# A change to a kernel

A Trainium2 kernel in raw Bass for eight cores. Each change is traced through the code before it is run; then its result is given, and at the end why.

## The inputs

From the reference program:

~~~python
kernel_name = 'mk_hybrid_d1_jaxref_1024_4c5985'
~~~

The reference program's inputs, by name, type and shape, before any split over the cores:

~~~text
L0_attn_a_x: float32 [8, 2048, 1024]
L0_attn_a_w_in: float32 [3072, 1024]
L0_attn_a_b_in: float32 [3072]
L0_attn_a_w_out: float32 [1024, 1024]
L0_attn_a_b_out: float32 [1024]
L0_attn_b_ln_g: float32 [1024]
L0_attn_b_ln_b: float32 [1024]
L0_attn_b_Wq: float32 [1024, 1024]
L0_attn_b_Wkv: float32 [1024, 128]
L0_attn_b_null_kv: float32 [2, 64]
L0_attn_b_null_attn_bias: float32 [16]
L0_attn_b_pb_w0: float32 [1, 1024]
L0_attn_b_pb_b0: float32 [1024]
L0_attn_b_pb_ln0_g: float32 [1024]
L0_attn_b_pb_ln0_b: float32 [1024]
L0_attn_b_pb_w1: float32 [1024, 1024]
L0_attn_b_pb_b1: float32 [1024]
L0_attn_b_pb_ln1_g: float32 [1024]
L0_attn_b_pb_ln1_b: float32 [1024]
L0_attn_b_pb_w2: float32 [1024, 16]
L0_attn_b_pb_b2: float32 [16]
L0_attn_b_Wo: float32 [1024, 1024]
L0_attn_b_out_ln_g: float32 [1024]
L0_attn_b_out_ln_b: float32 [1024]
L0_ffn_gate_W: float32 [1024, 8]
L0_ffn_W1: float32 [8, 1024, 512]
L0_ffn_b1: float32 [8, 512]
L0_ffn_W2: float32 [8, 512, 1024]
L0_ffn_b2: float32 [8, 1024]
L0_ffn_Ws1: float32 [1024, 512]
L0_ffn_bs1: float32 [512]
L0_ffn_Ws2: float32 [512, 1024]
L0_ffn_bs2: float32 [1024]
L0_ffn_route_scale: float32 []
~~~

## The kernel

This version passes the check below. Parts that the changes do not touch are left out, as marked.

~~~python
import contextlib
import numpy as np
import concourse.bass as bass
import concourse.mybir as mybir
from concourse.bass_utils import run_bass_kernel_spmd
F32 = mybir.dt.float32
BF16 = mybir.dt.bfloat16
AF = mybir.ActivationFunctionType
Alu = mybir.AluOpType
AX = mybir.AxisListType.X
NCORES = 8
L = 2048
D = 1024
NLT = 16
NHEAD = 16
DH = 64
# ... lines 17 to 22 stand in the diff
    nc = bass.Bass("TRN2", target_bir_lowering=False)
    def din(name, shape, dtype=F32):
        return nc.dram_tensor(name, shape, dtype, kind="ExternalInput").ap()
    X = din("x", [L, D])
# ... lines 27 to 29 left out
    BoutR = din("b_out_row", [1, D])
# ... lines 31 to 61 left out
    PbB2 = din("pb_b2c", [16, 1])
    PbW0T = din("pb_w0T", [128, 8])
    B0R = din("pb_b0_row", [1, D])
# ... lines 65 to 72 stand in the diff
    WinT_b = dscr("winT_b", [24, 128, 8, 128]).ap()
    WoutT_b = dscr("woutT_b", [8, 128, 1024]).ap()
    W1_b = dscr("w1_b", [8, 128, 4, 8, 128]).ap()
# ... lines 76 to 83 stand in the diff
    stack = contextlib.ExitStack()
    sm = {n: stack.enter_context(nc.semaphore(n)) for n in (
        "a_exp", "a_oproj", "a_pj", "a_pjm", "a_qk", "a_ratio", "a_recip",
# ... lines 87 to 89 left out
        "b_proj", "b_qev", "b_qk", "b_rb", "b_rec", "b_res",
        "b_rstd", "b_sumsq", "b_var", "b_vev", "b_vlog",
        "b_vmm", "b_vones", "b_vrev", "b_wscaled", "c_ones", "c_rs",
# ... lines 93 to 100 stand in the diff
        "ln_trans", "p_center", "p_l0", "p_l1",
        "p_l1_ev", "p_l2", "p_lnst",
        "p_act", "p_dve", "p_pe", "d_aw",
        "p_mask", "p_max", "p_mlog", "p_mrstd", "p_norm", "p_post",
        "p_silu0", "p_silu1", "p_sq", "p_stat", "p_tbl", "p_texp", "p_zero",
        "d_prow",
    )}
    for n in (
        "d_w1", "d_w2", "d_xs",
    ):
        sm[n] = [stack.enter_context(nc.semaphore(f"{n}{i}"))
                 for i in range(3)]
    for n in ("d_ys", "d_yg"):
        sm[n] = [stack.enter_context(nc.semaphore(f"{n}{i}"))
                 for i in range(4)]
    sm["d_x"] = [stack.enter_context(nc.semaphore(f"d_x{i}"))
                 for i in range(4)]
    sm["d_win"] = [stack.enter_context(nc.semaphore(f"d_win{i}"))
                   for i in range(6)]
    sm["d_eb"] = [stack.enter_context(nc.semaphore(f"d_eb{i}r"))
                  for i in range(4)]
    def sbuf(name, shape, dtype):
        return stack.enter_context(nc.sbuf_tensor(name, shape, dtype))
    stream = sbuf("stream", [128, NLT, 1024], F32)
    xnT = sbuf("xnT", [128, 8, 2048], BF16)
    arA = sbuf("arA", [128, 24576], BF16)
    arB = sbuf("arB", [128, 8192], BF16)
    arC = sbuf("arC", [128, 10240], BF16)
    arD = sbuf("arD", [128, 6144], BF16)
# ... lines 130 to 158 left out
        "p (a b) -> p a b", b=4)
    Sa = sbuf("Sa", [128, 2, 64], F32)
    Ra = sbuf("Ra", [128, 2, 64], F32)
# ... lines 162 to 172 stand in the diff
    psB = psB_h.ap()
    psA_bf = psA_h.ap().bitcast(BF16)
    psB_bf = psB_h.ap().bitcast(BF16)
    def cb(ar, off, shape):
        v = ar.ap()[:, off:off + int(np.prod(shape))]
        if len(shape) > 1:
            names = " ".join(f"d{i}" for i in range(len(shape)))
            v = v.rearrange(f"p ({names}) -> p {names}",
                            **{f"d{i}": s for i, s in enumerate(shape)})
        return v
    def cf(ar, off, shape):
        v = ar.ap().bitcast(F32)[:, off // 2:off // 2 + int(np.prod(shape))]
        if len(shape) > 1:
            names = " ".join(f"d{i}" for i in range(len(shape)))
            v = v.rearrange(f"p ({names}) -> p {names}",
                            **{f"d{i}": s for i, s in enumerate(shape)})
        return v
# ... lines 190 to 215 left out
    wring = cb(arC, 0, [6, 8, 128])
    esum = [cf(arC, 6144, [1024]), xn_tok.ap().rearrange(
        "p a c -> p (a c)").bitcast(F32)]
    escr = cb(arD, 0, [1024])
    RhT = cb(arD, 1024, [2, 128])[0:32, :, :]
    hsel = cb(arD, 1280, [16, 128])[0:32, :, :]
    boutR = cb(arD, 3328, [1024])[0:1, :]
    xtok = cb(arA, 0, [16, 1024])
    hsh = cb(arA, 16384, [2, 4, 512])
    ws1 = cb(arB, 0, [4, 8, 128])
# ... lines 226 to 232 stand in the diff
    ysb = cf(arA, 16384, [4, 1024])
    yg = [cf(arD, 0, [1024]), cf(arD, 2048, [1024]), cf(arD, 4096, [1024]),
          cf(arC, 6144, [1024])]
    xnTf = xnT.ap().rearrange("p a c -> p (a c)")
    w1r = [arC.ap()[:, 0:4096], xnTf[:, 0:4096], xnTf[:, 4096:8192]]
    w2r = [arC.ap()[:, 4096:8192], xnTf[:, 8192:12288], xnTf[:, 12288:16384]]
# ... lines 239 to 244 stand in the diff
    rs16 = [cf(arD, 5376 + 32 * i, [16]) for i in range(8)]
    rs8 = [cf(arD, 5632 + 16 * i, [8]) for i in range(3)]
    rcmp8 = cf(arD, 5680, [8, 8])
    rte = cf(arD, 5808, [NTILE])
# ... lines 249 to 254 stand in the diff
    ywork = cf(arD, 0, [1024])
    optT = xnT
    wq = cb(arB, 0, [8, 1024])
    wores = cb(arB, 0, [8, 1024])
    wkk = cb(arC, 0, [8, 128])
    wv = cb(arC, 1024, [8, 64])
    outg_b = cb(arC, 0, [1024])
    outb_b = cb(arC, 1024, [1024])
    kT = cb(arC, 2048, [2048])
    vA = cb(arC, 4096, [16, 128])
    ering = cb(arC, 6144, [3, 2, 512])
# ... lines 266 to 337 left out
    FFN_LN = (1, 3)
    def slot_loads(f, j):
        return f * ((NTILE - j % 3 + 2) // 3) + j // 3 + 1
    def ys_loads(f, i, q=0):
        return f * ((2 * NTILE - i + 3) // 4) + q // 4
    def ln_stats(v, st, lt):
        pa, g = lt % 2, (st - 1) * 16 + lt
        v.bn_stats(bnst[:, 2 * pa, :], stream[:, lt, 0:512])
        v.bn_stats(bnst[:, 2 * pa + 1, :],
                   stream[:, lt, 512:1024]).then_inc(sm["ln_stats"], 1)
# ... lines 348 to 351 left out
    def ln_rstd(a, st, lt):
        pa, g = lt % 2, (st - 1) * 16 + lt
        a.wait_ge(sm["ln_aggr"], g + 1)
        if g >= 2:
            a.wait_ge(sm["ln_norm"], g + 15)
        a.activation(lnscr[:, 4 * pa + 2:4 * pa + 3],
                     lnscr[:, 4 * pa + 1:4 * pa + 2], AF.Ln,
                     bias=eps2b[:] if st == 2 else epsb[:],
                     scale=1.00001 if st == 2 else 1.0
                     ).then_inc(sm["ln_log"], 1)
        a.wait_ge(sm["ln_log"], g + 1)
        a.activation(lnscr[:, 4 * pa + 3:4 * pa + 4],
                     lnscr[:, 4 * pa + 2:4 * pa + 3], AF.Exp,
                     scale=-0.5).then_inc(sm["ln_rstd"], 1)
# ... lines 366 to 369 left out
    def ln_norm(v, st, lt):
        pa, g = lt % 2, (st - 1) * 16 + lt
        v.wait_ge(sm["ln_rstd"], g + 1)
        v.tensor_scalar(xrow(st, lt), stream[:, lt, :],
# ... lines 374 to 376 left out
                        ).then_inc(sm["ln_norm"], 1)
    def ln_transpose(t, st, lt):
        base = 2048 + (lt % 2) * 1024
        t.wait_ge(sm["ln_norm"], st * 16 + lt + 1)
# ... lines 381 to 393 left out
        for i, lt in enumerate(lts):
# ... lines 395 to 398 left out
    def sync_prog(e):
        for dst, src in [(w0T, PbW0T), (posc, PosC),
# ... lines 401 to 406 left out
                         (routef[:], RouteF)]:
            e.dma_start(dst, src).then_inc(sm["d_const"], 16)
        e.wait_ge(sm["p_zero"], 1)
        e.wait_ge(sm["p_dve"], 11)
        for r in range(3):
# ... lines 412 to 429 stand in the diff
            e.dma_start(ebv(g, 0, n),
                        bass.AP(TBLh, (g % 8) * 2 * TW,
# ... lines 432 to 465 stand in the diff
        e.wait_ge(sm["p_zero"], 1)
        for r, src in enumerate([PbW0, B0R, OnesR]):
            e.dma_start(wrow[32 * r:32 * r + 1, :], src
                        ).then_inc(sm["d_cast"], 16)
        for dst, src in [(pbw2[:], PbW2t),
                         (ident[:], Ident), (gatesb[:], GateW),
                         (lnbTb[:], LnB), (nkz, NulKZ), (vnul, VNulP),
                         (flip, Flip), (routeb[:], RouteB)]:
# ... lines 474 to 489 left out
    def gpsimd_attn_a(e):
        e.wait_ge(sm["p_tbl"], 4)
# ... lines 492 to 494 left out
        for j in range(24):
# ... lines 496 to 502 left out
            if j == 11:
                for d_, s_ in [(W1_b, W1t), (Ws1_b, Ws1t), (W2_b, W2t),
                               (Ws2_b, Ws2t)]:
                    e.dma_start(d_, s_).then_inc(sm["d_ffn_cast"], 16)
    def gpsimd_ffn(e, f):
        e.wait_ge(sm["a_res" if f == 0 else "b_res"], 32 if f == 0 else 16)
# ... lines 509 to 550 stand in the diff
                    ).then_inc(sm["d_wq"], 16)
        e.wait_ge(sm["f_w2"], 2 * NTILE)
        e.dma_start(wkk, Wkkt).then_inc(sm["d_wkv"], 16)
        e.dma_start(wv, Wvt).then_inc(sm["d_wkv"], 16)
    def gpsimd_attn_b(e):
# ... lines 556 to 560 left out
        e.dma_start(outg_b, OutLnG.broadcast_to([128, D])
# ... lines 562 to 589 left out
        for lt in range(12, 16):
# ... lines 591 to 596 left out
    def tensor_pos_l0(e, rc, fcs):
        if rc > 1:
            e.wait_ge(sm["p_tbl"], rc - 1)
# ... lines 600 to 643 left out
    def tensor_attn_a(e):
        def job(kind, p, i):
# ... lines 646 to 672 left out
            mm.then_inc(sm["a_pjm"], 1)
        e.wait_ge(sm["ln_copy"], 16)
        e.wait_ge(sm["p_tbl"], 4)
# ... lines 676 to 678 left out
        for v in range(256):
# ... lines 680 to 684 left out
            for mc in range(2):
                for h in range(2):
                    hs = slice(64 * h, 64 * h + 64)
                    mm = e.matmul(abank(2 * v + h)[:, ts(mc, 512)],
# ... lines 689 to 691 left out
                    if mc == 1:
                        mm.then_inc(sm["a_qk"], 1)
# ... lines 694 to 698 left out
        for lt in range(NLT):
            if lt % 4 == 0:
                e.wait_ge(sm["a_pj"], A_INDEX[("spread", 7, lt // 4)] + 1)
            for dc in range(2):
# ... lines 703 to 706 left out
                for pp in range(0 if lt >= 12 else 7, 8):
                    mm = e.matmul(ps, vT[:, pp, ts(lt)],
# ... lines 709 to 711 left out
                if lt >= 12:
                    mm = e.matmul(ps, ones1[:], boutR[0:1, ts(dc, 512)],
                                  start=False, stop=True)
                mm.then_inc(sm["a_oproj"], 1)
    def tensor_ffn(e, f):
        st = FFN_LN[f]
        def gate(lt):
            e.wait_ge(sm["ln_copy"], st * 16 + lt + 1)
            for k in range(8):
                mm = e.matmul(psB[:, ts(lt, 8)], xnT[:, k, ts(lt)],
                              gatesb[:, k, :], start=(k == 0), stop=(k == 7))
            mm.then_inc(sm["f_gl"], 1)
        def shared1(lc):
            for m in range(4):
                if lc > 0:
                    e.wait_ge(sm["f_sgelu"], f * 16 + lc * 4 - 3 + m)
                for k in range(8):
                    mm = e.matmul(psA[:, ts(m, 512)], ws1[:, m, k, :],
                                  xnT[:, k, ts(lc, 512)],
                                  start=(k == 0), stop=(k == 7))
                mm.then_inc(sm["f_sw1"], 1)
        def shared2(lc):
            e.wait_ge(sm["f_sgelu"], f * 16 + lc * 4 + 4)
            for lt in range(4 * lc, 4 * lc + 4):
                if lt >= 2:
                    e.wait_ge(sm["f_sres"], f * 16 + lt - 1)
                for dc in range(2):
# ... lines 739 to 742 left out
                                 ws2[:, hc, ts(dc, 512)],
                                 start=(hc == 0), stop=False)
                    mm = e.matmul(o, g_extT[:, ts(lt)], b2e[:, ts(dc, 512)],
# ... lines 746 to 752 stand in the diff
                o = 2048 + a * 1024
                for k in range(8):
                    mm = e.transpose(psA_bf[:, o + k * 128:o + k * 128 + 128],
                                     xs[:, j % 3, a, ts(k)], ident[:])
                mm.then_inc(sm["f_t"], 1)
        def first(j):
            e.wait_ge(sm["d_w1"][j % 3], slot_loads(f, j) * 16)
            e.wait_ge(sm["f_xt"], 2 * (f * NTILE + j) + 2)
            for m in range(4):
                if j >= 1:
                    e.wait_ge(sm["f_gelu"],
                              4 * (f * NTILE + j - 1) + (m | 1) + 1)
                for k in range(8):
                    o = m * 1024 + k * 128
                    mm = e.matmul(psA[:, ts(m, 256)],
                                  w1r[j % 3][:, o:o + 128], xT[:, j % 2, k, :],
                                  start=(k == 0), stop=(k == 7))
                mm.then_inc(sm["f_w1"], 1)
        def second(j):
            e.wait_ge(sm["d_w2"][j % 3], slot_loads(f, j) * 16)
            e.wait_ge(sm["f_gelu"], 4 * (f * NTILE + j) + 4)
            for a in range(2):
                if j >= 1:
                    e.wait_ge(sm["f_yev"], 2 * (f * NTILE + j - 1) + a + 1)
                for dc in range(2):
                    for hc in range(4):
                        o = hc * 1024 + dc * 512
                        mm = e.matmul(psB[:, a * 1024 + dc * 512:
# ... lines 781 to 784 left out
                mm.then_inc(sm["f_w2"], 1)
        for lt in range(NLT):
# ... lines 787 to 789 left out
        gate(NLT - 1)
        e.wait_ge(sm["d_ws"], (f + 1) * 32)
        shared1(0)
        e.wait_ge(sm["f_m"], f + 1)
# ... lines 794 to 796 left out
        e.matmul(psB[:, 256:384], before, mb, start=True, stop=False)
        e.matmul(psB[:, 256:384], totb, tbefore, start=False, stop=True)
# ... lines 799 to 811 stand in the diff
        for lc in range(2, 4):
            shared1(lc)
# ... lines 814 to 816 left out
        rows(0)
        for j in range(NTILE):
            if j + 1 < NTILE:
                rows(j + 1)
# ... lines 821 to 824 left out
    def tensor_bproj(e, c, i):
# ... lines 826 to 832 left out
        for k in range(8):
            w = wkk[:, k, :] if i == 0 else wq[:, k, ts(i - 1)]
            mm = e.matmul(psA[:, ts(n % 4, 512)], w, xnT[:, k, ts(c, 512)],
                          start=(k == 0), stop=(k == 7))
        mm.then_inc(sm["b_proj"], 1)
    def tensor_bvalues(e, c):
        if c >= 1:
            e.wait_ge(sm["b_vev"], c)
        for j in range(4):
            for k in range(8):
                mm = e.matmul(psB[:, ts(j, 64)], xnT[:, k, ts(4 * c + j)],
                              wv[:, k, :], start=(k == 0), stop=(k == 7))
        mm.then_inc(sm["b_vmm"], 1)
# ... lines 846 to 851 left out
    def tensor_attn_b(e):
        e.wait_ge(sm["f_yev"], 2 * NTILE)
# ... lines 854 to 860 left out
        for k in range(8):
            mm = e.matmul(psB[0:1, 64:128], lnbTb[:, k:k + 1], wv[:, k, :],
                          start=(k == 0), stop=(k == 7))
        mm.then_inc(sm["b_bias_mm"], 1)
# ... lines 865 to 867 left out
        for lt in range(4):
# ... lines 869 to 886 left out
        def scores(g, n, t):
# ... lines 888 to 901 left out
            mm.then_inc(sm["b_qk"], 1)
        def values(g, n, t, r):
# ... lines 904 to 919 left out
            mm.then_inc(sm["b_av"], 1)
# ... lines 921 to 929 left out
        for lt in range(NLT):
# ... lines 931 to 933 left out
            for i in range(8):
                for dc in range(2):
                    mm = e.matmul(ybank(lt)[:, ts(dc, 512)],
# ... lines 937 to 939 left out
            mm.then_inc(sm["b_oproj"], 1)
    def scalar_prog(e):
        for lt in range(NLT):
# ... lines 943 to 947 left out
        e.activation(rcol[:, 2, :], rcol[:, 3, :], AF.Ln, bias=epsb[:],
                     scale=1.0).then_inc(sm["p_act"], 1)
# ... lines 950 to 953 left out
        for rc in range(4):
# ... lines 955 to 963 left out
            if rc == 0:
                e.wait_ge(sm["p_lnst"], 17)
                e.activation(lnb[:, 0, :], lnmv[:, :, 1], AF.Ln, bias=epsb[:],
                             scale=1.0).then_inc(sm["p_act"], 1)
# ... lines 968 to 973 left out
            for lt in range(4 * rc, 4 * rc + 4):
                if lt >= 4:
                    e.wait_ge(sm["ln_trans"], lt - 3)
                e.activation(xrow(0, lt), stream[:, lt, :], AF.Identity,
                             bias=lnb[:, 2, lt:lt + 1],
                             scale=lnb[:, 1, lt:lt + 1]
                             ).then_inc(sm["ln_norm"], 1)
# ... lines 981 to 988 left out
            for fc in range(8):
                e.wait_ge(sm["p_norm"], rc * 8 + fc + 1)
                e.activation(xh1[:, rc % 2, fc, :], h0[:, fc, :], AF.Silu,
                             bias=pbc[:, 5, fc:fc + 1],
                             scale=pbc[:, 4, fc:fc + 1]
# ... lines 994 to 996 left out
        e.activation(tblsb[:, 127:2175], tbl32, AF.Exp, bias=tb16[:, 1:2],
                     scale=1.0).then_inc(sm["p_texp"], 1)
        scalar_attn_a(e)
# ... lines 1000 to 1005 stand in the diff
                     bias=pbb2c[0:16, :], scale=1.0).then_inc(sm["p_tbl"], 1)
    def scalar_pos_silu0(e, rc):
        if rc >= 2:
            e.wait_ge(sm["p_l2"], rc - 1)
        for fc in range(8):
            e.wait_ge(sm["p_l0"], rc * 8 + fc + 1)
            e.activation(xh1[:, rc % 2, fc, :], psA[:, ts(fc % 2, 512)],
                         AF.Silu, bias=pbc[:, 2, fc:fc + 1],
                         scale=pbc[:, 1, fc:fc + 1]
                         ).then_inc(sm["p_silu0"], 1)
    def scalar_attn_a(e):
        for u in range(512):
# ... lines 1018 to 1027 left out
            else:
                if v >= 2:
                    e.wait_ge(sm["a_red"], v - 1)
                e.activation(esum[v % 2], abank(u), AF.Exp, bias=-CSTAB,
                             scale=0.125).then_inc(sm["a_exp"], 1)
    def scalar_ffn(e, f):
        for lt in range(NLT):
            ln_rstd(e, FFN_LN[f], lt)
        e.wait_ge(sm["f_gl"], (f + 1) * 16)
        e.activation(rt[0].rearrange("p a b -> p (a b)"), psB[:, 0:128],
                     AF.Sigmoid).then_inc(sm["f_sig"], 1)
        for lc in range(4):
            for m in range(4):
                e.wait_ge(sm["f_sw1"], f * 16 + lc * 4 + m + 1)
                if lc >= 2:
                    e.wait_ge(sm["f_sw2"], f * 16 + (lc - 2) * 4 + 4)
                e.activation(hsh[:, lc % 2, m, :], psA[:, ts(m, 512)],
                             AF.Gelu, bias=bs1T[:, m:m + 1], scale=1.0
                             ).then_inc(sm["f_sgelu"], 1)
        e.wait_ge(sm["f_b1"], f + 1)
        for j in range(NTILE):
            for m in range(4):
                e.wait_ge(sm["f_w1"], 4 * (f * NTILE + j) + (m | 1) + 1)
# ... lines 1051 to 1057 stand in the diff
            ln_rstd(e, 2, lt)
        e.wait_ge(sm["b_bias_ev"], 1)
        for c in range(4):
            for i in range(1, 9):
# ... lines 1062 to 1065 left out
                e.activation(qT[:, i - 1, ts(c, 512)], psA[:, ts(n % 4, 512)],
                             AF.Identity, bias=bqk[:, i - 1:i], scale=1.0
# ... lines 1068 to 1080 left out
        for g in range(NGEN):
            p = g % 8
            for n, t, r in slots(g):
# ... lines 1084 to 1090 left out
                else:
# ... lines 1092 to 1094 left out
                    e.activation(ering[:, r % 3, :, a:512],
                                 sbank(n)[:, :, a:512], AF.Exp, bias=-CSTAB,
                                 scale=0.125).then_inc(sm["b_exp"], 1)
# ... lines 1098 to 1100 left out
        def rstd(lt):
            e.wait_ge(sm["b_var"], 2 * lt + 2)
            e.activation(onrm[:, lt, 3:4], onrm[:, lt, 2:3], AF.Ln,
                         bias=epsb[:], scale=1.0).then_inc(sm["b_vlog"], 1)
            e.wait_ge(sm["b_vlog"], lt + 1)
            e.activation(onrm[:, lt, 2:3], onrm[:, lt, 3:4], AF.Exp,
                         scale=-0.5).then_inc(sm["b_rstd"], 1)
        for lt in range(NLT):
# ... lines 1109 to 1111 left out
            e.activation(biased[:, 0:1024], ybank(lt), AF.Identity,
                         scale=1.0 / 1024.0, accum_out=onrm[:, lt, 0:1]
# ... lines 1114 to 1121 left out
        rstd(NLT - 1)
    def vector_prog(e):
        for t, val in [(ones1, 1.0), (onesc, 1.0), (cm8, -CSTAB),
# ... lines 1125 to 1131 stand in the diff
        e.tensor_copy(rs_b[:], psB[:, 0:1]).then_inc(sm["c_rs"], 1)
        b0T = pbc[:, 0, :]
        e.tensor_tensor(pco[:, 0, :], w0T, w0T, Alu.mult)
# ... lines 1135 to 1139 left out
        e.tensor_reduce(pcs[:, 0:5], pco, axis=AX, op=Alu.add
# ... lines 1141 to 1150 left out
        e.tensor_scalar(rcol[:, 1, :], posc, pc5[:, 0:1], pc5[:, 5:6],
                        op0=Alu.mult, op1=Alu.add).then_inc(sm["p_dve"], 1)
# ... lines 1153 to 1157 left out
        e.tensor_scalar(rcol[:, 1, :], rcol[:, 2, :], pc5[:, 2:3], None,
                        op0=Alu.add).then_inc(sm["p_dve"], 1)
        e.wait_ge(sm["p_dve"], 7)
        e.tensor_tensor(rcol[:, 3, :], rcol[:, 1, :], rcol[:, 5, :],
                        Alu.subtract).then_inc(sm["p_dve"], 1)
# ... lines 1163 to 1174 left out
        for lt in range(NLT):
# ... lines 1176 to 1188 left out
        e.wait_ge(sm["p_tbl"], 4)
# ... lines 1190 to 1195 left out
        e.tensor_scalar(tb16[:, 3:4], tb16[:, 2:3], tb16[:, 1:2], -CSTAB,
                        op0=Alu.add, op1=Alu.add).then_inc(sm["p_max"], 1)
# ... lines 1198 to 1203 left out
        for lt in range(NLT):
# ... lines 1205 to 1247 left out
    def vector_attn_a(e):
# ... lines 1249 to 1273 left out
        for v in range(256):
# ... lines 1275 to 1279 left out
            e.tensor_reduce(Sa[:, p % 2, col:col + 1], esum[v % 2],
                            axis=AX, op=Alu.add).then_inc(sm["a_red"], 1)
            if v % 32 == 31:
                sa, ra = Sa[:, p % 2, :], Ra[:, p % 2, :]
                e.wait_ge(sm["a_red"], v + 1)
                e.tensor_tensor(sa[:, 0:32], sa[:, 0:32], sa[:, 32:64],
                                Alu.add).then_inc(sm["a_sum"], 1)
# ... lines 1287 to 1294 left out
        for n in range(32):
            ps = (psA, psB)[n % 6 // 4][:, ts(n % 6 % 4, 512)]
            dst = stream[:, n // 2, ts(n % 2, 512)]
            e.wait_ge(sm["a_oproj"], n + 1)
            e.scalar_tensor_tensor(dst, ps, 1.0, dst, op0=Alu.mult,
                                   op1=Alu.add).then_inc(sm["a_res"], 1)
        e.wait_ge(sm["a_res"], 32)
    def vector_route(e, f):
# ... lines 1303 to 1309 stand in the diff
            e.wait_ge(sm["f_rt"], n[0])
        def over8(x):
            return x.unsqueeze(2).broadcast_to([128, 16, 8])
        def over16(x):
            return x.unsqueeze(1).broadcast_to([128, 16, 8])
        e.wait_ge(sm["f_sig"], f + 1)
        done(e.tensor_scalar(sc, sg, rs_b[:, 0:1], None, op0=Alu.mult))
        done(e.tensor_reduce(m1, sc, axis=AX, op=Alu.max))
        done(e.tensor_tensor(eq, sc, over8(m1), Alu.is_equal))
        done(e.tensor_tensor(cd, eq, over16(em8), Alu.mult))
        done(e.tensor_reduce(a1, cd, axis=AX, op=Alu.min))
# ... lines 1321 to 1323 left out
        done(e.tensor_reduce(m2, sc2, axis=AX, op=Alu.max))
        done(e.tensor_tensor(eq, sc2, over8(m2), Alu.is_equal))
        done(e.tensor_tensor(cd, eq, over16(em8), Alu.mult))
        done(e.tensor_reduce(a2, cd, axis=AX, op=Alu.min))
        done(e.tensor_tensor(oh2, over16(em8), over8(a2), Alu.is_equal))
        e.tensor_tensor(mb.rearrange("p (a b) -> p a b", a=16), oh1, oh2,
                        Alu.add).then_inc(sm["f_m"], 1)
        e.tensor_tensor(tot, m1, m2, Alu.add).then_inc(sm["f_gsum"], 1)
        e.wait_ge(sm["f_tot"], f + 1)
        e.tensor_copy(totb, psB[:, 128:256]).then_inc(sm["f_totb"], 1)
        e.wait_ge(sm["f_gsum"], f + 1)
        done(e.reciprocal(inv, tot))
        e.wait_ge(sm["f_rank"], f + 1)
        done(e.tensor_tensor(
            rcmp8, psB[:, 384:392].unsqueeze(2).broadcast_to([128, 8, 8]),
            bnd.unsqueeze(1).broadcast_to([128, 8, 8]), Alu.is_gt))
        done(e.tensor_reduce(nt, rcmp8, axis=AX, op=Alu.add))
        done(e.tensor_tensor(rcmp8, low, nt.unsqueeze(1)
                             .broadcast_to([128, 8, 8]), Alu.mult))
        done(e.tensor_reduce(base, rcmp8, axis=AX, op=Alu.add))
        e.tensor_tensor(incl, base, nt, Alu.add)
        done(e.scalar_tensor_tensor(
            pos, over16(base), 256.0,
            psB[:, 256:384].rearrange("p (a b) -> p a b", a=16),
            op0=Alu.mult, op1=Alu.add))
        e.tensor_tensor(eq, oh1, pos, Alu.mult)
# ... lines 1350 to 1358 stand in the diff
        done(e.tensor_tensor(eq, oh2, over8(gwt[:, 1, :]), Alu.mult))
# ... lines 1360 to 1375 stand in the diff
        done(e.tensor_tensor(
            rb1, roh.unsqueeze(2).broadcast_to([128, NTILE, 4, 8]),
            b1T[:].rearrange("p (e m) -> p m e", m=4).unsqueeze(1)
# ... lines 1379 to 1385 stand in the diff
        e.wait_ge(sm["f_gtr"], f + 1)
        e.tensor_copy(g_extT, psB_bf[0:9, 2048:4096]
                      ).then_inc(sm["f_gext"], 1)
        for lt in range(NLT):
            e.wait_ge(sm["f_sw2"], f * 16 + lt + 1)
            for dc in range(2):
                o = stream[:, lt, ts(dc, 512)]
# ... lines 1393 to 1397 left out
        def rows(j):
            for a in range(2):
                e.wait_ge(sm["f_t"], 2 * (f * NTILE + j) + a + 1)
                if j >= 2:
                    e.wait_ge(sm["f_w1"], 4 * (f * NTILE + j - 2) + 4)
                e.tensor_copy(xT[:, j % 2, :, ts(a)],
                              psA_bf[:, 2048 + a * 1024:3072 + a * 1024]
                              .rearrange("p (k c) -> p k c", k=8)
                              ).then_inc(sm["f_xt"], 1)
        def results(j):
            for a in range(2):
                q = 2 * j + a
                e.wait_ge(sm["f_w2"], 2 * (f * NTILE + j) + a + 1)
                if f * 4 + q >= 4:
                    e.wait_ge(sm["d_ys"][q % 4], ys_loads(f, q % 4, q) * 16)
                e.tensor_copy(ysb[:, q % 4, :],
                              psB[:, a * 1024:a * 1024 + 1024]
                              ).then_inc(sm["f_yev"], 1)
# ... lines 1416 to 1422 left out
    def vector_combine(e, f, lt):
        for c in range(2):
            i = 2 * lt + c
            e.wait_ge(sm["d_yg"][i % 4], (f * 8 + i // 4 + 1) * 16)
            if c == 1:
                e.wait_ge(sm["f_first"], f * 16 + lt + 1)
# ... lines 1429 to 1431 left out
            op.then_inc(sm["f_first" if c == 0 else "f_res"], 1)
    def vector_bkv(e, c, step):
        if step == 0:
            e.wait_ge(sm["b_proj"], c * 9 + 1)
            e.tensor_scalar(
# ... lines 1437 to 1439 left out
                bqk[:, 8:9], None, op0=Alu.add).then_inc(sm["b_kev"], 1)
# ... lines 1441 to 1443 left out
            e.tensor_tensor(vtmp,
                            psB[:, 0:256].rearrange("p (a d) -> p a d", a=4),
                            bass.AP(bvb, 0, [[64, 128], [0, 4], [1, 64]]),
                            Alu.add).then_inc(sm["b_vev"], 1)
# ... lines 1448 to 1452 left out
    def vector_attn_b(e):
        e.memset(vA[:, :, 64:128], 1.0).then_inc(sm["b_vones"], 1)
        vector_combine(e, 0, 0)
        e.wait_ge(sm["f_res"], 1)
# ... lines 1457 to 1467 left out
        for lt in range(NLT):
            ln_norm(e, 2, lt)
            if lt + 1 < NLT:
                vector_combine(e, 0, lt + 1)
                e.wait_ge(sm["f_res"], lt + 2)
# ... lines 1473 to 1530 left out
        for lt in range(NLT):
# ... lines 1532 to 1544 left out
            e.scalar_tensor_tensor(stream[:, lt, :], yw, onrm[:, lt, 2:3],
                                   stream[:, lt, :], op0=Alu.mult,
                                   op1=Alu.add).then_inc(sm["b_res"], 1)
# ... lines 1548 to 1555 left out
def _host_prep(inputs):
# ... lines 1557 to 1584 left out
        np.concatenate([b2, bs2.reshape(1, D)], axis=0))
# ... lines 1586 to 1594 left out
        np.concatenate([Wk, Wk], axis=1).reshape(8, 128, 128)
# ... lines 1596 to 1627 left out
    d["pos_col"] = np.ascontiguousarray(
        np.arange(L, dtype=f).reshape(16, 128).T)
    d["ones_row"] = np.ones((1, D), f)
    d["pb_b0_row"] = gi("L0_attn_b_pb_b0").reshape(1, D)
# ... lines 1632 to 1635 left out
        hs[1, qt, qt, 64:128] = 1.0
    d["headsel"] = np.ascontiguousarray(hs.reshape(32, 2048))
    i8, i128 = np.arange(8), np.arange(128)
# ... lines 1639 to 1652 stand in the diff
    shared = _host_prep(inputs)
    x = np.asarray(inputs["L0_attn_a_x"], np.float32)
    nc = build_nc()
    in_maps = []
    for core in range(NCORES):
# ... lines 1658 to 1661 left out
    return np.stack([res.results[c]["out"] for c in range(NCORES)], axis=0)
~~~

## The check

Each version is built for the chip and then run in the instruction-level simulator with its race detector on. The run must end, and the outputs must be finite and agree with the reference within bounds. A version can fail by a data race, a semaphore race, a deadlock, NaN or inf, wrong values, a read of memory that it has not written, or a refusal by the build. The simulator fills memory that was never written with NaN and refuses most reads of bytes that still belong to an earlier tile. The race detector takes semaphore waits and drains, with what follows from them, as order. Queue order serves between TensorE's matmuls and transposes, except in the row-tile case below; on another engine it does not order a compute instruction's write after an earlier compute instruction's read, whatever the distance. It also counts as data races, when nothing orders them, two engines on one PSUM bank and 32-partition quadrant, reads included; two matmuls from different row tiles of one tiling mode into one bank and quadrant; and two Pool instructions in which different Q7 cores both read or both write the same 16 partitions, the cores being counted from each operand's start partition. A wait on an engine's compute instruction covers its earlier compute instructions. Most reads of SBUF or PSUM bytes last written under another tensor's name are refused, padding included.

## Change 1, to the kernel above

~~~diff
--- before.py
+++ after.py
@@ -17,6 +17,9 @@
 CSTAB = 8.0
 TW = 2176
 NTILE = 4096 // 256 + 7
+NCOL = 2 * NTILE
+TILE = [8 * (k % 3) + k // 3 for k in range(NTILE)]
+NYS = 4096 + 128
 def ts(i, n=128):
     return slice(i * n, (i + 1) * n)
 def build_nc():
@@ -65,8 +68,8 @@
     PosC = din("pos_col", [128, 16])
     Ident = din("ident", [128, 128])
     HeadSel = din("headsel", [32, 2048])
-    RouteF = din("route_f", [128, 112])
-    RouteB = din("route_b", [128, 392])
+    RouteF = din("route_f", [128, 184])
+    RouteB = din("route_b", [128, 536])
     OUT = nc.dram_tensor("out", [L, D], F32, kind="ExternalOutput").ap()
     def dscr(name, shape, dtype=BF16):
         return nc.dram_tensor(name, shape, dtype, kind="Internal")
@@ -76,8 +79,8 @@
     W2_b = dscr("w2_b", [8, 128, 4, 1024]).ap()
     Ws1_b = dscr("ws1_b", [128, 4, 8, 128]).ap()
     Ws2_b = dscr("ws2_b", [128, 4, 1024]).ap()
-    XS = dscr("xs", [NTILE * 256, D]).ap()
-    YS = dscr("ys", [NTILE * 256, D], F32).ap()
+    XN = dscr("xn", [L, D]).ap()
+    YS = dscr("ys", [NYS, D], F32).ap()
     TBLh = dscr("tbl", [NHEAD, TW])
     TBL = TBLh.ap()
     NBh = dscr("nullb", [NHEAD, 1], F32)
@@ -93,8 +96,8 @@
         "d_cast", "d_const", "d_eb0",
         "d_ffn_cast", "d_nb", "d_out", "d_outln",
         "d_pbw1", "d_tbl", "d_wkv", "d_wo", "d_wq",
-        "d_b2", "d_scat", "d_ws", "d_zero", "f_b1", "f_first", "f_gb",
-        "f_gelu", "f_gext", "f_gl", "f_gsum", "f_gtr", "f_m", "f_pos", "f_rank",
+        "d_b2", "d_xn", "d_ws", "f_oh", "f_map", "f_xidx", "f_b1", "f_first", "f_gb",
+        "f_gelu", "f_gext", "f_gl", "f_gsum", "f_gtr", "f_m", "f_rank",
         "f_res", "f_rt", "f_sgelu", "f_sig", "f_sres", "f_sw1", "f_sw2",
         "f_t", "f_tot", "f_totb", "f_w1", "f_w2", "f_widx", "f_xt", "f_yev",
         "ln_aggr", "ln_copy", "ln_log", "ln_norm", "ln_rstd", "ln_stats",
@@ -162,11 +165,10 @@
     bqk = sbuf("bqk", [128, 9], F32)
     gwt = sbuf("gwt", [128, 2, 16], F32)
     gext = sbuf("gext", [128, 16, 9], BF16)
-    posu = sbuf("posu", [128, 2, 16], mybir.dt.uint32)
     widx = sbuf("widx", [128, NTILE], mybir.dt.uint32)
     b1all = sbuf("b1all", [128, NTILE, 4], F32)
-    routef = sbuf("routef", [128, 112], F32)
-    routeb = sbuf("routeb", [128, 392], BF16)
+    routef = sbuf("routef", [128, 184], F32)
+    routeb = sbuf("routeb", [128, 536], BF16)
     psA_h = stack.enter_context(nc.psum_tensor("psA", [128, 2048], F32))
     psB_h = stack.enter_context(nc.psum_tensor("psB", [128, 2048], F32))
     psA = psA_h.ap()
@@ -226,7 +228,10 @@
     ws2 = cb(arB, 4096, [4, 1024])
     g_extT = cb(arD, 0, [2048])[0:9, :]
     b2e = cb(arD, 2048, [1024])[0:9, :]
-    zrow = cb(arC, 8192, [1024])
+    xidx = arC.ap().bitcast(mybir.dt.uint32)[:, 4096:4096 + NCOL]
+    yidx = arC.ap().bitcast(mybir.dt.uint32)[:, 4160:4160 + NCOL]
+    ohx = cb(arA, 7680, [32, 3, NCOL])
+    ohb = cb(arA, 12288, [32, 128])
     xs = cb(arA, 0, [3, 2, 1024])
     xT = cb(arA, 6144, [2, 8, 256])
     hd = cb(arA, 10240, [2, 4, 256])
@@ -239,6 +244,9 @@
     em8, bnd = routef[:, 0:8], routef[:, 8:16]
     low = routef[:, 16:80].rearrange("p (a b) -> p a b", a=8)
     tno, pidx, eno = routef[:, 80:103], routef[:, 103:104], routef[:, 104:112]
+    pidx1, padx, pady = (routef[:, 112 + i:113 + i] for i in range(3))
+    skipc, colno = routef[:, 115:115 + NTILE], routef[:, 138:138 + NCOL]
+    iota, ltno = routeb[:, 392:520], routeb[:, 520:536]
     before, tbefore = routeb[:, 0:128], routeb[:, 128:256]
     esel, ones128 = routeb[:, 256:264], routeb[:, 264:392]
     rt = [cf(arD, 3072 + 256 * i, [16, 8]) for i in range(9)]
@@ -249,6 +257,12 @@
     rcmpt = cf(arD, 3072, [NTILE, 8])
     rb1 = cf(arD, 3072, [NTILE, 4, 8])
     roh = cf(arD, 4608, [NTILE, 8])
+    p12 = cf(arD, 5376 + 32 * 6, [32])
+    phi = cf(arD, 4976, [32])
+    plow = cb(arD, 5040, [32])
+    rsk, rwi = (cf(arD, 3456 + 64 * i, [NTILE]) for i in range(2))
+    rmap = cf(arD, 3456, [3, NCOL])
+    rno, rtk, rxi, ryi = (cf(arD, 3072 + 96 * i, [NCOL]) for i in range(4))
     mb = cb(arD, 5864, [128])
     totb = cb(arD, 5992, [128])
     qT = cb(arA, 0, [8, 2048])
@@ -412,18 +426,18 @@
             e.dma_start(prow[32 * r:32 * r + 1, :],
                         rowst[16 * r:16 * r + 16, :]
                         ).then_inc(sm["d_prow"], 16)
-        e.wait_ge(sm["p_tbl"], 1)
-        e.dma_start(XS.rearrange("(n p) c -> p n c", p=128),
-                    zrow.unsqueeze(1).broadcast_to([128, NTILE * 2, 1024])
-                    ).then_inc(sm["d_zero"], 16)
         sync_ffn(e, 0)
         e.wait_ge(sm["d_tbl"], 16)
         for i in range(4):
             e.wait_ge(sm["d_ys"][i], ys_loads(1, i) * 16)
+        for i in range(4):
+            sync_results(e, 0, i)
         e.dma_start(arA.ap()[:, EBASE:EBASE + 8192].rearrange(
             "p (h x) -> p h x", h=16),
             bass.AP(TBLh, 0, [[1, 128], [TW, 16], [1, 512]])
             ).then_inc(sm["d_eb0"], 16)
+        for i in range(4, 2 * NLT):
+            sync_results(e, 0, i)
         for g in range(8, NGEN):
             n = EBN[g // 8]
             e.wait_ge(sm["b_mul"], TILE0[eb_last(g) + 1])
@@ -432,34 +446,26 @@
                                 [[1, 128], [TW, 2], [1, n]])
                         ).then_inc(sm["d_eb"][g % 4], 16)
         sync_ffn(e, 1)
-        for lt in range(NLT):
-            e.wait_ge(sm["f_res"], 16 + lt + 1)
-            e.dma_start(OUT[ts(lt), :], stream[:, lt, :]
-                        ).then_inc(sm["d_out"], 16)
+        for i in range(4):
+            e.wait_ge(sm["d_ys"][i], ys_loads(2, i) * 16)
+        for i in range(2 * NLT):
+            sync_results(e, 1, i)
         e.wait_ge(sm["d_out"], NLT * 16)
     def sync_ffn(e, f):
         e.wait_ge(sm["a_res" if f == 0 else "b_res"], 32 if f == 0 else 16)
         e.wait_ge(sm["d_ffn_cast"], 64)
         e.dma_start(ws1, Ws1_b).then_inc(sm["d_ws"], 16)
         e.dma_start(ws2, Ws2_b).then_inc(sm["d_ws"], 16)
-        e.wait_ge(sm["d_scat"], (f + 1) * 512)
-        def load(j):
-            if j >= 3:
-                e.wait_ge(sm["f_t"], 2 * (f * NTILE + j - 3) + 2)
-            e.dma_start(xs[:, j % 3, :, :], XS[ts(j, 256), :].rearrange(
-                "(a p) c -> p a c", p=128)).then_inc(sm["d_xs"][j % 3], 16)
-        for j in range(3):
-            load(j)
-        for j in range(NTILE + 1):
-            if j + 3 < NTILE:
-                load(j + 3)
-            if j == 0:
-                continue
-            for a in range(2):
-                q = 2 * (j - 1) + a
-                e.wait_ge(sm["f_yev"], f * NTILE * 2 + q + 1)
-                e.dma_start(YS[ts(q), :], ysb[:, q % 4, :]
-                            ).then_inc(sm["d_ys"][q % 4], 16)
+        for lt in range(NLT):
+            e.wait_ge(sm["ln_norm"], FFN_LN[f] * 16 + lt + 1)
+            e.dma_start(XN[ts(lt), :], xtok[:, lt, :]
+                        ).then_inc(sm["d_xn"], 16)
+    def sync_results(e, f, i):
+        if i >= 4:
+            e.wait_ge(sm["f_res"], f * 16 + (i - 4) // 2 + 1)
+        e.dma_start(yg[i % 4],
+                    YS[0:4096, :].rearrange("(l p c) d -> l p c d", p=128, c=2)
+                    [i // 2, :, i % 2, :]).then_inc(sm["d_yg"][i % 4], 16)
     def gpsimd_prog(e):
         e.memset(wrow, 0.0)
         e.memset(prow, 0.0).then_inc(sm["p_zero"], 1)
@@ -509,42 +515,62 @@
         e.dma_start(b2e, B2E).then_inc(sm["d_b2"], 16)
         e.wait_ge(sm["d_ffn_cast"], 64)
         e.wait_ge(sm["f_widx"], f + 1)
-        def weights(j):
-            if j >= 3:
-                e.wait_ge(sm["f_w1"], 4 * (f * NTILE + j - 3) + 4)
-            elif j >= 1:
-                e.wait_ge(sm["f_sw1"], (f + 1) * 16)
-            at = bass.IndirectOffsetOnAxis(ap=widx[:, j:j + 1], axis=0)
-            e.indirect_dma_start(w1r[j % 3], None, W1_b.rearrange(
-                "e p m k c -> (e p) (m k c)"), at
-                ).then_inc(sm["d_w1"][j % 3], 16)
-            if j >= 3:
-                e.wait_ge(sm["f_w2"], 2 * (f * NTILE + j - 3) + 2)
-            e.indirect_dma_start(w2r[j % 3], None, W2_b.rearrange(
-                "e p h c -> (e p) (h c)"), at
-                ).then_inc(sm["d_w2"][j % 3], 16)
-        weights(0)
-        e.wait_ge(sm["d_zero"], 16)
-        for lt in range(NLT):
-            for c in range(2):
-                e.indirect_dma_start(
-                    XS, bass.IndirectOffsetOnAxis(ap=posu[:, c, lt:lt + 1],
-                                                  axis=0),
-                    xtok[:, lt, :], None).then_inc(sm["d_scat"], 16)
-        for j in range(1, NTILE):
-            weights(j)
+        def at(idx, c):
+            return bass.IndirectOffsetOnAxis(ap=idx[:, c:c + 1], axis=0)
+        def weights1(k):
+            if k >= 3:
+                e.wait_ge(sm["f_w1"], 4 * (f * NTILE + k - 3) + 4)
+            e.indirect_dma_start(w1r[k % 3], None, W1_b.rearrange(
+                "e p m k c -> (e p) (m k c)"), at(widx, TILE[k]),
+                bounds_check=lim[0], oob_is_err=False
+                ).then_inc(sm["d_w1"][k % 3], 16)
+        def weights2(k):
+            if k >= 3:
+                e.wait_ge(sm["f_w2"], 2 * (f * NTILE + k - 3) + 2)
+            e.indirect_dma_start(w2r[k % 3], None, W2_b.rearrange(
+                "e p h c -> (e p) (h c)"), at(widx, TILE[k]),
+                bounds_check=lim[0], oob_is_err=False
+                ).then_inc(sm["d_w2"][k % 3], 16)
+        def rows(k):
+            if k >= 3:
+                e.wait_ge(sm["f_t"], 2 * (f * NTILE + k - 3) + 2)
+            for a in range(2):
+                e.indirect_dma_start(xs[:, k % 3, a, :], None, XN,
+                                     at(xidx, 2 * TILE[k] + a),
+                                     bounds_check=lim[1], oob_is_err=False
+                                     ).then_inc(sm["d_xs"][k % 3], 16)
+        def results(k):
+            for a in range(2):
+                q = 2 * k + a
+                e.wait_ge(sm["f_yev"], f * NTILE * 2 + q + 1)
+                e.indirect_dma_start(YS, at(yidx, 2 * TILE[k] + a),
+                                     ysb[:, q % 4, :], None,
+                                     bounds_check=lim[2], oob_is_err=False
+                                     ).then_inc(sm["d_ys"][q % 4], 16)
+        lim = [e.to_reg(n) for n in (1023, L - 1, NYS - 1)]
+        weights1(0)
+        weights2(0)
+        e.wait_ge(sm["d_xn"], (f + 1) * 256)
+        e.wait_ge(sm["f_xidx"], f + 1)
+        for k in range(3):
+            rows(k)
+        e.wait_ge(sm["f_sw1"], (f + 1) * 16)
+        for k in (1, 2):
+            weights1(k)
+            weights2(k)
+        rows(3)
+        for k in range(NTILE):
+            if k + 4 < NTILE:
+                rows(k + 4)
+            if k + 3 < NTILE:
+                weights1(k + 3)
+            if k >= 1:
+                results(k - 1)
+                if k + 2 < NTILE:
+                    weights2(k + 2)
+        results(NTILE - 1)
         if f == 0:
             gpsimd_bweights(e)
-        for i in range(4):
-            e.wait_ge(sm["d_ys"][i], ys_loads(f + 1, i) * 16)
-        for i in range(2 * NLT):
-            lt, c = i // 2, i % 2
-            if i >= 4:
-                e.wait_ge(sm["f_res"], f * 16 + (i - 4) // 2 + 1)
-            e.indirect_dma_start(
-                yg[i % 4], None, YS,
-                bass.IndirectOffsetOnAxis(ap=posu[:, c, lt:lt + 1], axis=0)
-                ).then_inc(sm["d_yg"][i % 4], 16)
     def gpsimd_bweights(e):
         e.wait_ge(sm["f_sw2"], 16)
         e.dma_start(wq, Wqm.rearrange("a p c -> p a c")
@@ -746,7 +772,7 @@
                                   start=False, stop=True)
                 mm.then_inc(sm["f_sw2"], 1)
         def rows(j):
-            e.wait_ge(sm["d_xs"][j % 3], slot_loads(f, j) * 16)
+            e.wait_ge(sm["d_xs"][j % 3], slot_loads(f, j) * 32)
             for a in range(2):
                 if j >= 1:
                     e.wait_ge(sm["f_xt"], 2 * (f * NTILE + j - 1) + a + 1)
@@ -799,13 +825,20 @@
         e.matmul(psB[:, 384:392], totb, esel, start=True, stop=True
                  ).then_inc(sm["f_rank"], 1)
         shared1(1)
+        e.wait_ge(sm["f_oh"], f + 1)
+        for g in [*range(16, 32), *range(16)]:
+            n = 3 if g >= 16 else 2
+            mm = e.matmul(psB[:, 512:512 + n * NCOL], ohb[:, g, :],
+                          ohx[:, g, 0:n, :].rearrange("p a c -> p (a c)"),
+                          start=(g == 16), stop=(g == 15))
+        mm.then_inc(sm["f_map"], 1)
         e.wait_ge(sm["f_gb"], f + 1)
         for lt in range(NLT):
             mm = e.transpose(psB_bf[0:9, 2048 + lt * 128:2176 + lt * 128],
                              gext[:, lt, :], ident[:])
         mm.then_inc(sm["f_gtr"], 1)
         e.wait_ge(sm["f_gext"], f + 1)
-        e.wait_ge(sm["f_widx"], f + 1)
+        e.wait_ge(sm["f_xidx"], f + 1)
         e.wait_ge(sm["d_b2"], (f + 1) * 16)
         shared2(0)
         shared2(1)
@@ -1000,6 +1033,10 @@
         scalar_ffn(e, 0)
         scalar_attn_b(e)
         scalar_ffn(e, 1)
+        for lt in range(NLT):
+            e.wait_ge(sm["f_res"], 16 + lt + 1)
+            e.dma_start(OUT[ts(lt), :], stream[:, lt, :]
+                        ).then_inc(sm["d_out"], 16)
     def scalar_pos_table(e, rc):
         e.wait_ge(sm["p_l2"], rc + 1)
         e.activation(tbl32[:, ts(rc, 512)], psA[0:16, 0:512], AF.Identity,
@@ -1051,7 +1088,7 @@
                 if j >= 2:
                     e.wait_ge(sm["f_w2"], 2 * (f * NTILE + j - 2) + 2)
                 e.activation(hd[:, j % 2, m, :], psA[:, ts(m, 256)], AF.Gelu,
-                             bias=b1all[:, j, m:m + 1], scale=1.0
+                             bias=b1all[:, TILE[j], m:m + 1], scale=1.0
                              ).then_inc(sm["f_gelu"], 1)
     def scalar_attn_b(e):
         for lt in range(4):
@@ -1125,7 +1162,6 @@
                        (epsb, 1e-5), (eps2b, 1e-10)]:
             e.memset(t[:], val)
         e.wait_ge(sm["d_const"], 17 * 16)
-        e.memset(zrow, 0.0)
         e.memset(gext[:, :, 8:9], 1.0)
         e.memset(ones1f[:], 1.0).then_inc(sm["c_ones"], 1)
         e.wait_ge(sm["p_pe"], 1)
@@ -1303,7 +1339,7 @@
         sg, sc, eq, oh1, sc2, cd, oh2, ga, pos = rt
         m1, a1, m2, a2, tot, inv, p1, p2 = rs16
         nt, base, incl = rs8
-        n = [f * 28]
+        n = [f * 36]
         def done(op):
             op.then_inc(sm["f_rt"], 1)
             n[0] += 1
@@ -1350,9 +1386,39 @@
         done(e.tensor_tensor(cd, oh2, pos, Alu.mult))
         e.tensor_reduce(p1, eq, axis=AX, op=Alu.add)
         done(e.tensor_reduce(p2, cd, axis=AX, op=Alu.add))
-        e.tensor_copy(posu[:, 0, :], p1)
-        e.tensor_copy(posu[:, 1, :], p2).then_inc(sm["f_pos"], 1)
-        e.wait_ge(sm["f_pos"], f + 1)
+        done(e.tensor_scalar(phi, p12, 1.0 / 128.0, -63.5 / 128.0,
+                             op0=Alu.mult, op1=Alu.add))
+        done(e.tensor_scalar(phi, phi, 12582912.0, 12582912.0,
+                             op0=Alu.add, op1=Alu.subtract))
+        e.scalar_tensor_tensor(plow, phi, -128.0, p12, op0=Alu.mult,
+                               op1=Alu.add)
+        e.wait_ge(sm["d_xn"], (f + 1) * 256)
+        done(e.tensor_tensor(
+            ohx[:, :, 2, :], phi.unsqueeze(2).broadcast_to([128, 32, NCOL]),
+            colno.unsqueeze(1).broadcast_to([128, 32, NCOL]), Alu.is_equal))
+        e.tensor_tensor(ohb, plow.unsqueeze(2).broadcast_to([128, 32, 128]),
+                        iota.unsqueeze(1).broadcast_to([128, 32, 128]),
+                        Alu.is_equal)
+        e.tensor_scalar(ohx[:, :, 0, :], ohx[:, :, 2, :], pidx1, None,
+                        op0=Alu.mult)
+        for c in range(2):
+            i = e.tensor_tensor(
+                ohx[:, ts(c, 16), 1, :], ohx[:, ts(c, 16), 2, :],
+                ltno.unsqueeze(2).broadcast_to([128, 16, NCOL]), Alu.mult)
+        i.then_inc(sm["f_oh"], 1)
+        done(e.tensor_tensor(
+            rcmpt, incl.unsqueeze(1).broadcast_to([128, NTILE, 8]),
+            tno.unsqueeze(2).broadcast_to([128, NTILE, 8]), Alu.is_le))
+        done(e.tensor_reduce(rte, rcmpt, axis=AX, op=Alu.add))
+        done(e.tensor_scalar(rte, rte, 7.0, None, op0=Alu.min))
+        e.memset(rsk[:, 0:1], 0.0)
+        e.tensor_scalar(rwi, rte, 128.0, pidx, op0=Alu.mult, op1=Alu.add)
+        done(e.tensor_tensor(rsk[:, 1:NTILE], rte[:, 1:NTILE],
+                             rte[:, 0:NTILE - 1], Alu.is_equal))
+        done(e.tensor_tensor(rsk, rsk, skipc, Alu.mult))
+        e.tensor_tensor(widx[:], rwi, rsk, Alu.add
+                        ).then_inc(sm["f_widx"], 1)
+        e.wait_ge(sm["f_widx"], f + 1)
         e.tensor_tensor(gwt[:, 0, :], m1, inv, Alu.mult)
         done(e.tensor_tensor(gwt[:, 1, :], m2, inv, Alu.mult))
         e.tensor_tensor(ga, oh1, over8(gwt[:, 0, :]), Alu.mult)
@@ -1360,16 +1426,22 @@
         e.tensor_tensor(gext[:, :, 0:8], ga, eq, Alu.add
                         ).then_inc(sm["f_gb"], 1)
         e.wait_ge(sm["f_gb"], f + 1)
-        done(e.tensor_tensor(
-            rcmpt, incl.unsqueeze(1).broadcast_to([128, NTILE, 8]),
-            tno.unsqueeze(2).broadcast_to([128, NTILE, 8]), Alu.is_le))
-        done(e.tensor_reduce(rte, rcmpt, axis=AX, op=Alu.add))
-        done(e.tensor_scalar(rte, rte, 7.0, None, op0=Alu.min))
-        done(e.tensor_scalar(cd.rearrange("p a b -> p (a b)")[:, 0:NTILE],
-                             rte, 128.0, pidx, op0=Alu.mult, op1=Alu.add))
-        e.tensor_copy(widx[:], cd.rearrange("p a b -> p (a b)")[:, 0:NTILE]
-                      ).then_inc(sm["f_widx"], 1)
-        e.wait_ge(sm["f_widx"], f + 1)
+        e.wait_ge(sm["f_map"], f + 1)
+        done(e.tensor_copy(rmap.rearrange("p a c -> p (a c)"),
+                           psB[:, 512:512 + 3 * NCOL]))
+        mp, ml, mc = (rmap[:, i, :] for i in range(3))
+        e.tensor_scalar(rno, mp, 0.0, None, op0=Alu.is_equal)
+        done(e.scalar_tensor_tensor(rtk, ml, 128.0, mp, op0=Alu.mult,
+                                    op1=Alu.add))
+        e.scalar_tensor_tensor(rxi, rno, padx, rtk, op0=Alu.mult, op1=Alu.add)
+        done(e.scalar_tensor_tensor(ryi, rtk, 2.0, mc, op0=Alu.mult,
+                                    op1=Alu.add))
+        e.tensor_scalar(xidx, rxi, -1.0, None, op0=Alu.add)
+        done(e.scalar_tensor_tensor(ryi, rno, pady, ryi, op0=Alu.mult,
+                                    op1=Alu.add))
+        e.tensor_scalar(yidx, ryi, -2.0, None, op0=Alu.add
+                        ).then_inc(sm["f_xidx"], 1)
+        e.wait_ge(sm["f_xidx"], f + 1)
         done(e.tensor_tensor(
             roh, rte.unsqueeze(2).broadcast_to([128, NTILE, 8]),
             eno.unsqueeze(1).broadcast_to([128, NTILE, 8]), Alu.is_equal))
@@ -1379,7 +1451,7 @@
             .broadcast_to([128, NTILE, 4, 8]), Alu.mult))
         e.tensor_reduce(b1all[:], rb1, axis=AX, op=Alu.add
                         ).then_inc(sm["f_b1"], 1)
-        assert n[0] == f * 28 + 28, n
+        assert n[0] == f * 36 + 36, n
     def vector_ffn(e, f):
         ln_vector(e, FFN_LN[f], list(range(NLT)))
         vector_route(e, f)
@@ -1639,14 +1711,21 @@
     row = np.concatenate([i8 - 8, 256 * i8,
                           (i8[:, None] > i8[None, :]).reshape(64),
                           np.arange(NTILE)]).astype(f)
+    kept = i128 % 8 == i128 // 8 // 2
+    place = np.stack([i128, i128 + 1, np.where(kept, i128, 4096 + i128) + 1,
+                      np.where(kept, 4096, 8192) + i128 + 2], axis=1)
+    more = np.array([k not in (0, 8, 16) for k in range(NTILE)])
+    skip = 1024 * more[None, :] * ~kept[:, None]
+    rows = np.tile(np.arange(NCOL), (128, 1))
     d["route_f"] = np.ascontiguousarray(np.concatenate(
-        [np.tile(row, (128, 1)), i128.reshape(128, 1).astype(f),
-         np.tile(i8.astype(f), (128, 1))], axis=1))
+        [np.tile(row, (128, 1)), place[:, 0:1], np.tile(i8, (128, 1)),
+         place[:, 1:4], skip, rows], axis=1).astype(f))
     t, ex = i128 // 8, i128 % 8
     d["route_b"] = np.ascontiguousarray(np.concatenate(
         [i128[:, None] < i128[None, :],
          (t[:, None] < t[None, :]) & (ex[:, None] == ex[None, :]),
-         ex[:, None] == i8[None, :], np.ones((128, 128), bool)],
+         ex[:, None] == i8[None, :], np.ones((128, 128), bool),
+         np.tile(i128, (128, 1)), np.tile(np.arange(16), (128, 1))],
         axis=1).astype(f))
     return d
 def kernel(**inputs):
~~~

### Trace

1. Hunks in order.
- Constants: NCOL = 46, TILE, NYS = 4224.
- RouteF grows to 184 columns, RouteB to 536.
- XS is dropped, XN [2048, 1024] is added, YS shrinks to 4224 rows.
- Semaphores: d_zero, d_scat, f_pos go; d_xn, f_oh, f_map, f_xidx come.
- posu goes. New views: xidx and yidx in arC; ohx and ohb in arA; phi, plow, rsk, rwi, rmap, rno..ryi in arD.
- Sync: the zero fill goes; XN stores and plain yg loads come.
- Pool: scatter to XS becomes row gathers from XN; results become indirect scatters to YS; weight loads skip rows.
- PE: map matmuls into psB[:, 512:650], and d_xs is counted by 32.
- ACT: OUT stores, and the b1all column becomes TILE[j].
- DVE: route arithmetic. Host: the tables.

2. Tables. `row` has 8+8+64+23 = 103 columns, then 1, 8, 3, 23, 46 give 184. The slices 112:115, 115:138 and 138:184 agree. RouteB: 392+128+16 = 536. TILE gives 0, 8, 16, 1, 9, 17, ..., k=20 gives 22, k=21 gives 7, k=22 gives 15: every tile once. SBUF growth is 288+288 bytes less 128 for posu, which is small.

3. Does the route count hold? Added `done` calls: phi twice, ohx, rcmpt, rte, min, rsk twice, rmap, rtk, ryi twice, which is 12. Four old ones go (rcmpt, rte, min, cd). 28+8 = 36 matches the assert.

4. Position arithmetic. p12 starts at 5376+192 = 5568 and covers rs16[6] and rs16[7], that is p1 and p2. phi rounds (p−63.5)/128: for p = 128k the fraction is −0.496, for 128k+127 it is +0.496, so phi = p//128, at most 45. plow is 0..127, exact in bf16. ohx plane 0 holds the partition plus one (at most 128), plane 1 lt, plane 2 the one-hot; all are exact.

5. DVE hazards. plow has no increment, but the following `done(ohx ...)` waits on a later DVE instruction and so covers it before ohb reads it. phi and plow lie in rt[7] (4864..5120), which ga overwrites later; several `done` waits after the ohb and ohx reads stand between. rmap is 3456..3732 over sc and eq; eq's last reader is gext, and `e.wait_ge(sm["f_gb"], f + 1)` closes that. rno..ryi end at 3452, below rmap. rcmpt's reader finished at `done(rte)`. rsk's column 0 memset and rwi are covered by the `done` on rsk[:, 1:]. roh ends at 4976, and rb1 comes after another wait. No unordered reuse appears.

6. ohx spans arA 7680..12096 and ohb 12288..16384, over xtok. The XN stores read xtok; DVE waits `d_xn` at (f+1)*256 = 16*16 before either write. PE's transposes of xtok precede ln_copy, f_gl, f_sig. Within this FFN the later overwriters are xT (6144..10240, DVE after f_map) and hd (10240..12288, ACT after f_w1, behind the map on PE). Pool's gathers write only 0..6144. Ordered.

7. Map matmuls. g = 16 starts with 138 columns, 17..31 add 138, and 0..15 add 92. Plane 2 therefore marks second choices only. The start clears psB bank 1; no other group is open there, since rank and positions lie in bank 0 and the gext transposes in banks 2 and 3. The DVE copy of bank 1 follows f_map; shared2 writes psB only after PE waits f_xidx. While DVE reads bank 1, PE may do the transposes, which use other banks. Closed.

8. Indices. A filled slot gives rtk = 128*lt + p + 1, hence xidx = token and yidx = 2*token + choice, matching "(l p c) d". An empty slot has rno = 1 and rtk = 0: xidx is p if kept, else 4096+p, above 2047 and skipped; yidx is 4096+p if kept, else 8192+p, skipped. Are all 4096 YS rows written before a load? Every token choice has one slot below 5888, and sync waits all d_ys at 12, 12, 11, 11 times 16. Yes.

9. Skipped rows keep stale xs. On slots 0..2 these bytes are xtok's, written under arA, finite. The stale rows stay in their own output rows. For weights, rsk is 1 where a tile's expert equals the previous tile's; TILE[k]−1 is TILE[k−3], the same ring slot, so what stands there is right for the skipped rows. Tiles 0, 8, 16 have skip 0, so the first fill is complete, in both layers.

10. xidx and yidx are at arC bf16 8192..8284 and 8320..8412, beyond w2r[0] and yg[3] (both end at 8192). ering reaches 9216, but the attention that writes it needs combined rows, which follow d_yg and thus all d_ys. For f = 1, b_res comes before the new writes. Earlier users of arC above 8192 may be in omitted lines; the a_res chain precedes the first write.

11. Deadlock on Pool? At k = 0: rows(4) needs f_t of tile 1, which PE issues at j = 0 before first(0); weights1(3) needs first(0). Middle, k = 10: rows(14) needs transposes of tile 11, after second(8), whose w2 was issued at step 6 (weights2(k+2)). At k = 22 only results(21) runs, then results(22). No cycle. d_xs gets two DMAs of 16 per load: `slot_loads(f, j) * 32`; the next load of a slot waits f_t, so a wait cannot be filled by a later one.

12. Sync: four yg loads, eb0, then loads 4..31 waiting f_res up to 14. DVE combines lt from these loads; no later sync DMA is seen to be needed before that. d_yg reaches 8*16 per slot and layer. OUT from ACT raises d_out to 256, and sync waits for that.

13. Does anything order writers of a YS dump row? Kept empty slots of several columns write row 4096+p. DMA q+4 follows q through the ysb wait on d_ys, but q and q+1 are unordered; the Trainium skill's DMA page says a common queue does not order two DMAs. With up to 23 tiles for about 20 used, an all-empty tile makes both its halves name the same 16 dump rows. Nobody reads rows 4096 and up, so values are safe. Whether the detector resolves an indirect destination to rows is not printed. The passing version ran 32 unordered scatters into XS with disjoint rows, which shows only that whole-tensor overlap is not charged. This stays the one open suspicion.

14. Weighing: arithmetic, reuse, banks, counts and queue order all close. The riskiest access is the shared dump rows of YS, not closed by any wait; it would be a data race if row addresses are tracked. Otherwise the riskiest new write is ohx over xtok, closed by DVE's `d_xn` wait. The forecast is a pass, with the data race as the main alternative.

Verdict before the run: it passes the check (chance of passing: 64 in 100).

### Result

The version failed with a data race.

~~~text
RaceCondition: Single-core race (core 0)
WRITE(ys) without proper synchronization with prior op WRITE(ys) that updates d_ys1 to 32, but this WRITE only waited on d_ys1 >= 16. Both are SDMA packets (numbered per (queue, engine) ring, over the whole run, in the order their producers registered them): prior is packet #80 on SWDGE queue 0 (qPoolDynamic) engine 11; current is packet #86 on SWDGE queue 0 (qPoolDynamic) engine 11: same ring (engine 11), but no packet from #80 up to (not including) #86 carries DMB or WB, and a bit on the later packet itself orders nothing before it. Remedy: DMB or WB on the earlier packet (or one between the [cut]
Prior Instruction I-19639 :  PL DMACopy out=[dt.float32@ys_set:[[1024, 4224], [1, 1024]]] in=[dt.float32@arA_set+9216:[[12288, 128], [1, 1024]], dt.uint32@arC_set+4193:[[5120, 128], [1, 1]], R[Pool_val_4223_19584]] queue=qPoolDynamic mode=Copy oob_is_err=False cce_op=AluOpType.bypass single_packet=False ant_dge_precooked=False  update:S[d_ys1]+=16
Current Instruction I-19650 :  PL DMACopy out=[dt.float32@ys_set:[[1024, 4224], [1, 1024]]] in=[dt.float32@arA_set+11264:[[12288, 128], [1, 1024]], dt.uint32@arC_set+4163:[[5120, 128], [1, 1]], R[Pool_val_4223_19584]] queue=qPoolDynamic mode=Copy oob_is_err=False cce_op=AluOpType.bypass single_packet=False ant_dge_precooked=False  update:S[d_ys3]+=16
~~~

## Trying a fix

Step 13 found it: the prior, yidx column 33 (4193-4160; q = 5, d_ys1 to 32), and the current, column 3 (4163; q = 7, d_ys3), write dump row 4096+p unordered. `pady` ignores the column; each column needs its own rows. The remedy line is cut.

~~~diff
--- before.py
+++ after.py
@@ -20,5 +20,5 @@
 NCOL = 2 * NTILE
 TILE = [8 * (k % 3) + k // 3 for k in range(NTILE)]
-NYS = 4096 + 128
+NYS = 4096 + 16 * NCOL
 def ts(i, n=128):
     return slice(i * n, (i + 1) * n)
@@ -264,4 +264,5 @@
     rmap = cf(arD, 3456, [3, NCOL])
     rno, rtk, rxi, ryi = (cf(arD, 3072 + 96 * i, [NCOL]) for i in range(4))
+    rdi = cf(arD, 3744, [NCOL])
     mb = cb(arD, 5864, [128])
     totb = cb(arD, 5992, [128])
@@ -1435,9 +1436,9 @@
                                     op1=Alu.add))
         e.scalar_tensor_tensor(rxi, rno, padx, rtk, op0=Alu.mult, op1=Alu.add)
+        e.scalar_tensor_tensor(rdi, colno, pady, rno, op0=Alu.add, op1=Alu.mult)
         done(e.scalar_tensor_tensor(ryi, rtk, 2.0, mc, op0=Alu.mult,
                                     op1=Alu.add))
         e.tensor_scalar(xidx, rxi, -1.0, None, op0=Alu.add)
-        done(e.scalar_tensor_tensor(ryi, rno, pady, ryi, op0=Alu.mult,
-                                    op1=Alu.add))
+        done(e.tensor_tensor(ryi, ryi, rdi, Alu.add))
         e.tensor_scalar(yidx, ryi, -2.0, None, op0=Alu.add
                         ).then_inc(sm["f_xidx"], 1)
@@ -1714,5 +1715,6 @@
     kept = i128 % 8 == i128 // 8 // 2
     place = np.stack([i128, i128 + 1, np.where(kept, i128, 4096 + i128) + 1,
-                      np.where(kept, 4096, 8192) + i128 + 2], axis=1)
+                      np.where(kept, 4096 + i128 // 8 * NCOL, 8192 + i128) + 2],
+                     axis=1)
     more = np.array([k not in (0, 8, 16) for k in range(NTILE)])
     skip = 1024 * more[None, :] * ~kept[:, None]
~~~

An empty kept slot now names row 4096 + 46*(p//8) + column. The kept partitions have distinct p//8 from 0 to 15, so the 736 rows of a layer are distinct and end at 4831, the new bound; skipped indices stay above it. `rdi` fills arD 3744..3836, clear of `rmap` and free after f_gb, and the `done` on ryi covers it. The count stays 36. Across layers the b_res chain orders rewrites. A second fault hidden by the first remains the main risk. Chance of passing: 80 in 100.

The patched version passed the check.

The run confirms that dump rows disjoint by column remove the race; the patched version was not run on a chip. The patch cures the fault: the overlap itself is gone, and no wait was added. It gives up no overlap of DMAs and no part of the change; it costs 608 more rows of `YS`, the scratch view `rdi` and one more DVE instruction in each layer. "Each column needs its own rows" asked for more than the rule does: by the printed waits scatter q + 4 follows q through `d_ys`, so four sets of dump rows, chosen by q % 4, would also keep unordered scatters apart; that was not run. The hunks were tested only together.

## Why change 1 failed

Two writes that can touch the same row need an order from semaphore waits or drains, or, within one ring, from a barrier bit (DMB or WB) as the message names it; these two scatters had none of them. The check compares the rows that an indirect scatter names, and the error message and the Trainium skill's DMA page agree that one ring does not order two writes. Before the change, scatters into `XS` named disjoint rows and waited `d_zero`, and the plain stores `YS[ts(q), :]` were disjoint, so neither needed an order among themselves.

Only the checker objects: both are plain writes, and the sole reader takes `YS[0:4096, :]`. That chip judgement rests on the code; not run.

The trace in hindsight. Step 13 reached the shared dump rows and the missing order, then left them open: "Whether the detector resolves an indirect destination to rows is not printed." Its next sentence could not settle that: 32 scatters to XS with disjoint rows and no waits between them pass both a check that compares rows and one that ignores indirect destinations. The two runs settle it, since the failure went away in the patched version once the rows were disjoint. Before the run, an unordered overlap that no wait closed should have weighed as a likely race. "Nobody reads rows 4096 and up, so values are safe" bears on the values and the chip, but the message charges two unordered writes without any reader.

The step's example of an all-empty tile was narrower than its own "Kept empty slots of several columns": `kept` holds for p = 127, so any two columns with an empty tail share row 4223. The 1792 empty slots (5888 less 4096) touch at least 14 of the 46 columns. "About 20 used" was a guess.

Step 14 said that reuse and queue order "all close", which step 13 had just denied for the dump rows; it repeated the open doubt and still forecast a pass. The recounts in steps 3, 4, 8 and 11 hold.

To carry over. When a change sends unused rows of several indirect scatters to a dump area, compute the dump row for two columns and check that any two scatters in flight together name different rows. Under this check, unread rows still race.
